# A change to a kernel

A Trainium2 kernel in Tile for eight cores. Each change is traced through the code before it is run; then its result is given, and at the end why.

## The inputs

From the reference program:

~~~python
kernel_name = 'mk_vit_tower_postln_d1_tok_img768_r4_d61e68'
~~~

The reference program's inputs, by name, type and shape, before any split over the cores:

~~~text
x: bfloat16 [64, 224, 224, 3]
L0_tok_W: bfloat16 [192, 768]
L0_tok_b: bfloat16 [192]
L0_tok_cls_token: bfloat16 [1, 1, 192]
L0_tok_pos_embed: bfloat16 [1, 197, 192]
L0_attn_w_in: bfloat16 [768, 192]
L0_attn_w_conv: bfloat16 [384, 1, 4]
L0_attn_w_xproj: bfloat16 [33, 384]
L0_attn_w_dt: bfloat16 [384, 1]
L0_attn_b_dt: bfloat16 [384]
L0_attn_a_log: bfloat16 [384, 16]
L0_attn_d_param: bfloat16 [384]
L0_attn_w_out: bfloat16 [192, 384]
L0_ffn_W_qkv: bfloat16 [576, 192]
L0_ffn_b_qkv: bfloat16 [576]
L0_ffn_W_gate: bfloat16 [8, 192]
L0_ffn_b_gate: bfloat16 [8]
L0_ffn_A: bfloat16 [8, 16, 192]
L0_ffn_B_lora: bfloat16 [8, 576, 16]
L0_ffn_W_proj: bfloat16 [192, 192]
L0_ffn_b_proj: bfloat16 [192]
~~~

## The kernel

This version passes the check below.

~~~python
from concourse import mybir
BF = mybir.dt.bfloat16
F32 = mybir.dt.float32
F16 = mybir.dt.float16
F32R = mybir.dt.float32r
AL = mybir.AluOpType
AF = mybir.ActivationFunctionType
AX = mybir.AxisListType
NIMG = 8
T = 197
TP = 198
KA, KB = 116, 82
SHIFT = 24.0
QS = (0, 98)
KW = (98, 99)
def input_shard_spec():
    return {"x": (("core_a", "core_b", "hbm"), None, None, None)}
def kernel(tc, ins, outs):
    nc = tc.nc
    out = outs[0]
    mm, tr = nc.tensor.matmul, nc.tensor.transpose
    V, S, G = nc.vector, nc.scalar, nc.gpsimd
    from contextlib import ExitStack
    with ExitStack() as st:
        cp = st.enter_context(tc.sbuf_pool(name="cp", bufs=1))
        wk = st.enter_context(tc.sbuf_pool(name="wk", bufs=2))
        w4 = st.enter_context(tc.sbuf_pool(name="w4", bufs=4))
        pu = st.enter_context(tc.psum_pool(name="pu", bufs=2))
        py = st.enter_context(tc.psum_pool(name="py", bufs=1))
        pm = st.enter_context(tc.psum_pool(name="pm", bufs=3))
        ld_cm = tc.sbuf_pool(name="ld", bufs=1)
        ld = ld_cm.__enter__()
        def psf(p, n):
            t = pm.tile([128, 512], F32, name="mm", tag="mm")
            return t[:p, :n]
        def psb(p, n):
            t = pm.tile([128, 1024], BF, name="mb", tag="mm")
            return t[:p, :n]
        def psh(p, n):
            t = pm.tile([128, 1024], F16, name="mh", tag="mm")
            return t[:p, :n]
        x = ins["x"]
        xts = {}
        def load_x(b):
            for h in range(2):
                t = wk.tile([98, 768], BF, name="xt", tag="xt", bufs=4)
                src = x[b, h * 112:(h + 1) * 112, :, :].rearrange("(i r) (j w) c -> i j r (w c)", r=16, w=16)
                for i in range(7):
                    nc.sync.dma_start(out=t[i * 14:(i + 1) * 14, :].rearrange("p (r q) -> p r q", r=16), in_=src[i])
                xts[b, h] = t
        wtok = ld.tile([96, 2, 768], BF, name="wtok")
        nc.sync.dma_start(out=wtok[:], in_=ins["L0_tok_W"].rearrange("(m p) k -> p m k", p=96))
        load_x(0)
        pos = ld.tile([99, 2, 192], BF, name="pos")
        for h in range(2):
            nc.gpsimd.dma_start(out=pos[:, h, :], in_=ins["L0_tok_pos_embed"][0, QS[h]:QS[h] + 99, :])
        tokb = ld.tile([96, 2], BF, name="tokb")
        nc.gpsimd.dma_start(out=tokb[:], in_=ins["L0_tok_b"].rearrange("(m p) -> p m", p=96))
        clsT = ld.tile([96, 2], BF, name="clsT")
        nc.gpsimd.dma_start(out=clsT[:], in_=ins["L0_tok_cls_token"][0, 0, :].rearrange("(m p) -> p m", p=96))
        win = ld.tile([128, 6, 192], BF, name="win")
        nc.sync.dma_start(out=win[:], in_=ins["L0_attn_w_in"].rearrange("(j p) k -> p j k", p=128))
        wcv = ld.tile([128, 3, 4], BF, name="wcv")
        nc.sync.dma_start(out=wcv[:], in_=ins["L0_attn_w_conv"].rearrange("(j p) o k -> p j (o k)", p=128))
        wxp = ld.tile([33, 384], BF, name="wxp")
        nc.sync.dma_start(out=wxp[:], in_=ins["L0_attn_w_xproj"][:, :])
        wdtb = ld.tile([128, 3], BF, name="wdtb")
        nc.sync.dma_start(out=wdtb[:], in_=ins["L0_attn_w_dt"].rearrange("(j p) o -> p (j o)", p=128))
        bdt = cp.tile([128, 3], BF, name="bdt")
        nc.sync.dma_start(out=bdt[:], in_=ins["L0_attn_b_dt"].rearrange("(j p) -> p j", p=128))
        alog = ld.tile([128, 3, 16], BF, name="alog")
        nc.sync.dma_start(out=alog[:], in_=ins["L0_attn_a_log"].rearrange("(j p) n -> p j n", p=128))
        dpar = ld.tile([128, 3], BF, name="dpar")
        nc.sync.dma_start(out=dpar[:], in_=ins["L0_attn_d_param"].rearrange("(j p) -> p j", p=128))
        load_x(1)
        wout = ld.tile([96, 2, 384], BF, name="wout")
        nc.sync.dma_start(out=wout[:], in_=ins["L0_attn_w_out"].rearrange("(m p) k -> p m k", p=96))
        wqkv = ld.tile([96, 6, 192], BF, name="wqkv")
        nc.sync.dma_start(out=wqkv[:], in_=ins["L0_ffn_W_qkv"].rearrange("(m p) k -> p m k", p=96))
        wg = ld.tile([8, 192], BF, name="wg")
        nc.sync.dma_start(out=wg[:], in_=ins["L0_ffn_W_gate"][:, :])
        la = ld.tile([128, 192], BF, name="la")
        nc.sync.dma_start(out=la[:], in_=ins["L0_ffn_A"].rearrange("n r d -> (n r) d"))
        lb = ld.tile([96, 6, 8, 16], BF, name="lb")
        for j in range(6):
            nc.sync.dma_start(out=lb[:, j], in_=ins["L0_ffn_B_lora"][:, j * 96:(j + 1) * 96, :].rearrange("n p r -> p n r"))
        wpj = ld.tile([96, 2, 192], BF, name="wpj")
        nc.sync.dma_start(out=wpj[:], in_=ins["L0_ffn_W_proj"].rearrange("(m p) k -> p m k", p=96))
        ones = ld.tile([128, 128], BF, name="ones")
        V.memset(ones[:], 1.0)
        ident = cp.tile([128, 128], BF, name="ident")
        G.affine_select(out=ident[:], in_=ones[:], pattern=[[-1, 128]], compare_op=AL.is_equal, fill=0.0, base=0, channel_multiplier=1)
        identf = cp.tile([128, 128], F32, name="identf")
        V.tensor_copy(identf[:], ident[:])
        identh = cp.tile([128, 128], F16, name="identh")
        V.tensor_copy(identh[:], ident[:])
        identr = cp.tile([128, 128], F32R, name="identr")
        V.tensor_copy(identr[:], ident[:])
        identc = cp.tile([128, 96], BF, name="identc")
        V.memset(identc[96:128], 0.0)
        V.tensor_copy(identc[:96], ident[:96, :96])
        mhalf = cp.tile([128, 2], F32, name="mhalf")
        V.memset(mhalf[:], -0.5)
        sht = cp.tile([128, 1], F32, name="sht")
        V.memset(sht[:], -SHIFT)
        wtr = ld.tile([96, 2, 768], BF, name="wtr")
        for m in range(2):
            eng = V if m == 0 else G
            eng.tensor_copy(wtr[:, m].rearrange("p (q c) -> p c q", c=3), wtok[:, m].rearrange("p (c q) -> p c q", c=3))
        wtT = cp.tile([128, 6, 192], BF, name="wtT")
        for g in range(2):
            ps = psb(128, 576)
            for kk in range(3):
                for m in range(2):
                    k = g * 3 + kk
                    tr(ps[:, kk * 192 + m * 96: kk * 192 + m * 96 + 96], wtr[:, m, k * 128:(k + 1) * 128], ident[:96, :96])
            S.copy(wtT[:, g * 3:(g + 1) * 3, :].rearrange("p a b -> p (a b)"), ps)
        posT = cp.tile([96, 2, T], F32, name="posT")
        ps = psb(96, 400).rearrange("p (m t) -> p m t", m=2)
        for m in range(2):
            for h in range(2):
                tr(ps[:, m, QS[h]:QS[h] + KW[h]], pos[:KW[h], h, m * 96:(m + 1) * 96], ident[:KW[h], :KW[h]])
        tokbf = cp.tile([96, 2], F32, name="tokbf")
        V.tensor_copy(tokbf[:], tokb[:])
        for m in range(2):
            V.tensor_scalar(posT[:, m, 1:], ps[:, m, 1:T], tokbf[:, m:m + 1], None, op0=AL.add)
            V.tensor_tensor(posT[:, m, 0:1], ps[:, m, 0:1], clsT[:, m:m + 1], op=AL.add)
        wcvf = ld.tile([128, 3, 4], F32, name="wcvf")
        V.tensor_copy(wcvf[:], wcv[:])
        dgC = cp.tile([128, 3, 4, 128], F32R, name="dgC")
        for j in range(3):
            for k in range(4):
                G.tensor_scalar(dgC[:, j, k, :], ident[:], wcvf[:, j, k:k + 1], 0.5, op0=AL.mult, op1=AL.mult)
        wiT = cp.tile([128, 2, 768], BF, name="wiT")
        G.memset(wiT[96:128], 0.0)
        for m in range(2):
            ps = psb(96, 768)
            for j in range(6):
                tr(ps[:, j * 128:(j + 1) * 128], win[:, j, m * 96:(m + 1) * 96], ident[:])
            S.copy(wiT[:96, m, 0:384], ps[:, 0:384])
            S.mul(wiT[:96, m, 384:768], ps[:, 384:768], 0.5)
        wdt = cp.tile([128, 3], F32, name="wdt")
        V.tensor_copy(wdt[:], wdtb[:])
        onesh = cp.tile([33, 128], F16, name="onesh")
        V.memset(onesh[:], 1.0)
        wxf = cp.tile([128, 3, 80], F32R, name="wxf")
        V.tensor_scalar(wxf[:], ones[:, 0:80].unsqueeze(1).to_broadcast([128, 3, 80]), 0.0, None, op0=AL.mult)
        ps = psb(128, 108).rearrange("p (j k) -> p j k", j=3)
        for j in range(3):
            tr(ps[:, j, :33], wxp[:, j * 128:(j + 1) * 128], ident[:33, :33])
        V.tensor_copy(wxf[:, :, 32:33], ps[:, :, 0:1])
        V.tensor_copy(wxf[:, :, 0:16], ps[:, :, 1:17])
        V.tensor_copy(wxf[:, :, 64:80], ps[:, :, 17:33])
        amat = cp.tile([128, 3, 16], F32, name="amat")
        S.activation(amat[:], alog[:], AF.Exp)
        V.tensor_scalar(amat[:], amat[:], -1.0, None, op0=AL.mult)
        dparf = cp.tile([128, 3], F32, name="dparf")
        V.tensor_copy(dparf[:], dpar[:])
        dgD = cp.tile([128, 3, 128], F32R, name="dgD")
        for j in range(3):
            V.tensor_scalar(dgD[:, j, :], ident[:], dparf[:, j:j + 1], None, op0=AL.mult)
        xT = [cp.tile([128, 6, 2, T], BF, name=f"xT{p}") for p in range(1)]
        ab = [cp.tile([128, 2, 4, TP], F32, name=f"ab{p}") for p in range(3)]
        h1T = [cp.tile([128, 2, T], F16, name=f"h1T{p}") for p in range(3)]
        for t in xT:
            G.memset(t[:, :, :, 0:1], 0.0)
        for t in ab:
            G.memset(t[:, :, :, 0:1], 0.0)
        for t in h1T:
            G.memset(t[96:128], 0.0)
            G.memset(t[96:97], 1.0)
        hhs = [cp.tile([128, 2, 2, TP], BF, name=f"hh{p}") for p in range(3)]
        hls = [cp.tile([128, 2, 2, TP], BF, name=f"hl{p}") for p in range(3)]
        for t in hhs + hls:
            G.memset(t[:, :, :, T:], 0.0)
            G.memset(t[96:128], 0.0)
        x0r = [cp.tile([128, 2, 4 + TP], F32R, name=f"x0r{p}") for p in range(2)]
        for t in x0r:
            V.tensor_scalar(t[:, :, 0:4], ones[:, 0:8].rearrange("p (a b) -> p a b", a=2), 0.0, None, op0=AL.mult)
        Mp = [[cp.tile([128, 16, k], F16, name=f"M{p}{k}") for k in (KA, KB)] for p in range(4)]
        dTp = [cp.tile([128, 4, 384], F16, name=f"dT{p}") for p in range(2)]
        for a, b in Mp:
            G.memset(a[96:128], 0.0)
            V.memset(b[64:128], 0.0)
        for t in dTp:
            G.memset(t[64:128], 0.0)
        W = {}
        PE, ACT, DVE, POOL = range(4)
        free_at = [0.0] * 4
        ends = {}
        banks = [0.0] * 3
        LAT = 130.0
        def B(eng, cost, after=None, al=0, fr=0, tag=None, lag=0.0):
            return (eng, cost, after, al, fr, tag, lag)
        class Stream:
            def __init__(self, gen, bonus=0.0):
                self.gen, self.bonus, self.prev, self.held = gen, bonus, (0.0, -1), 0
                self.spec = next(gen)
            def start(self):
                eng, cost, after, al, fr, tag, lag = self.spec
                t = free_at[eng]
                if after is None:
                    t = max(t, self.prev[0] + (LAT if self.prev[1] != eng else 60.0))
                else:
                    for k in after:
                        if k is None:
                            t = max(t, self.prev[0] + (LAT if self.prev[1] != eng else 60.0))
                        elif k not in ends:
                            return None
                        else:
                            e = ends[k]
                            t = max(t, e[0] + (LAT if e[1] != eng else 60.0))
                if al and not fr:
                    if not banks:
                        return None
                    t = max(t, min(banks) + LAT)
                elif al and not banks:
                    return None
                return t
            def go(self, t):
                eng, cost, after, al, fr, tag, lag = self.spec
                if al:
                    banks.remove(min(banks))
                end = t + cost
                free_at[eng] = end
                self.prev = (end, eng)
                if fr:
                    banks.append(end)
                if tag is not None:
                    ends[tag] = (end + lag, eng)
                self.spec = next(self.gen, None)
        def schedule(streams):
            while streams:
                best = None
                for q in streams:
                    t = q.start()
                    if t is not None and (best is None or t - q.bonus < best[0]):
                        best = (t - q.bonus, t, q)
                best[2].go(best[1])
                streams = [q for q in streams if q.spec is not None]
        def late_setup():
            yield B(ACT, 900, al=1, fr=1)
            woT = cp.tile([128, 3, 192], F32R, name="woT")
            ps = psb(128, 576).rearrange("p (j k) -> p j k", j=3)
            for j in range(3):
                for m in range(2):
                    tr(ps[:, j, m * 96:(m + 1) * 96], wout[:, m, j * 128:(j + 1) * 128], ident[:96, :96])
            S.copy(woT[:], ps)
            W["woT"] = woT
            yield B(ACT, 900, al=1, fr=1)
            wq = cp.tile([128, 2, 2, 12, 32], BF, name="wq")
            wv = cp.tile([128, 2, 12, 17], BF, name="wv")
            G.memset(wq[:], 0.0)
            G.memset(wv[:], 0.0)
            G.memset(wv[96:97, 1, :, 16:17], 1.0)
            blq = cp.tile([128, 2, 12, 32], BF, name="blq")
            blv = cp.tile([128, 12, 17], BF, name="blv")
            G.memset(blq[:], 0.0)
            G.memset(blv[:], 0.0)
            bq = ins["L0_ffn_b_qkv"]
            for i in range(2):
                nc.sync.dma_start(out=wq[96:97, 1, i, :, 0:16], in_=bq[i * 192:(i + 1) * 192].rearrange("(o h c) -> o h c", o=1, c=16))
            nc.sync.dma_start(out=wv[96:97, 1, :, 0:16], in_=bq[384:576].rearrange("(o h c) -> o h c", o=1, c=16))
            for i in range(3):
                ps = psb(96, 384).rearrange("p (m k) -> p m k", m=2)
                for m in range(2):
                    for jj in range(2):
                        tr(ps[:, m, jj * 96:(jj + 1) * 96], wqkv[:, i * 2 + jj, m * 96:(m + 1) * 96], ident[:96, :96])
                src = ps.rearrange("p m (h c) -> p m h c", c=16)
                if i < 2:
                    for m in range(2):
                        S.copy(wq[:96, m, i, :, 0:16], src[:, m])
                else:
                    for m in range(2):
                        S.copy(wv[:96, m, :, 0:16], src[:, m])
                ps = psb(128, 192)
                for jj in range(2):
                    tr(ps[:, jj * 96:(jj + 1) * 96], lb[:, i * 2 + jj].rearrange("p n r -> p (n r)"), ident[:96, :96])
                src = ps.rearrange("p (h c) -> p h c", c=16)
                dst = blq[:, i, :, 0:16] if i < 2 else blv[:, :, 0:16]
                S.mul(dst, src, 2.0)
                yield B(ACT, 900, al=1, fr=1)
            wga = cp.tile([128, 2, 136], BF, name="wga")
            G.memset(wga[96:128], 0.0)
            nc.sync.dma_start(out=wga[96:97, 1, 0:8], in_=ins["L0_ffn_b_gate"].rearrange("(o n) -> o n", o=1))
            ps = psb(96, 272).rearrange("p (m k) -> p m k", m=2)
            for m in range(2):
                tr(ps[:, m, 0:8], wg[:, m * 96:(m + 1) * 96], ident[:8, :8])
                tr(ps[:, m, 8:136], la[:, m * 96:(m + 1) * 96], ident[:])
            S.copy(wga[:96], ps)
            yield B(ACT, 900, al=1, fr=1)
            wpT = cp.tile([96, 2, 192], BF, name="wpT")
            ps = psb(96, 384).rearrange("p (m k) -> p m k", m=2)
            for m in range(2):
                for j in range(2):
                    tr(ps[:, m, j * 96:(j + 1) * 96], wpj[:, j, m * 96:(m + 1) * 96], ident[:96, :96])
            S.copy(wpT[:], ps)
            rI = cp.tile([128, 192], BF, name="rI")
            G.memset(rI[96:128], 0.0)
            G.memset(rI[:96, 0:96], 0.0)
            G.tensor_copy(rI[:96, 96:192], ident[:96, :96])
            nc.sync.dma_start(out=rI[96:97, :], in_=ins["L0_ffn_b_proj"].rearrange("(o n) -> o n", o=1))
            W.update(wq=wq, wv=wv, blq=blq, blv=blv, wga=wga, wpT=wpT, rI=rI)
            yield B(ACT, 900, al=1, fr=1)
        def fl(ap):
            return ap.rearrange("p b t -> p (b t)")
        def front(p, r):
            first = [("U", 24 * (p - 1))] if p > 0 else []
            if p > 2:
                first.append(("op", 2 * (p - 3) + 1))
            for bb in range(2):
                for h in range(2):
                    xt = xts[2 * p + bb, h]
                    yield B(PE, 300, after=first, al=1)
                    ps = psb(128, 588).rearrange("p (k t) -> p k t", k=6)
                    for k in range(6):
                        tr(ps[:, k, :], xt[:, k * 128:(k + 1) * 128], ident[:98, :98])
                    yield B(ACT, 541, fr=1)
                    S.copy(xT[0][:, :, bb, 1 + h * 98:1 + h * 98 + 98], ps)
            if p < 3:
                load_x(2 * p + 2)
                load_x(2 * p + 3)
            hh, hl = hhs[p % 3], hls[p % 3]
            r.update(hh=hh, hl=hl)
            hf, pss = [], []
            for m in range(2):
                yield B(PE, 1020, al=1)
                ps = psf(96, 394)
                for k in range(6):
                    mm(ps, wtT[:, k, m * 96:(m + 1) * 96], xT[0][:, k].rearrange("p b t -> p (b t)"), start=(k == 0), stop=(k == 5))
                yield B(DVE, 480, fr=1, tag=("hf", p, m))
                f = wk.tile([96, 2, T], F32, name="hf", tag="th", bufs=2)
                V.tensor_tensor(f[:], ps.rearrange("p (b t) -> p b t", b=2), posT[:, m:m + 1, :].to_broadcast([96, 2, T]), op=AL.add)
                yield B(ACT, 422)
                S.copy(hh[:96, m, :, 0:T], f[:])
                yield B(POOL, 883)
                G.tensor_tensor(hl[:96, m, :, 0:T], f[:], hh[:96, m, :, 0:T], op=AL.subtract)
            yield from mamba_in(p, r)
        def inproj(r, c):
            ps = psf(128, 2 * TP)
            i = 0
            for t in (r["hh"], r["hl"]):
                for m in range(2):
                    mm(ps, wiT[:, m, c * 128:(c + 1) * 128], fl(t[:, m]), start=(i == 0), stop=(i == 3))
                    i += 1
            return ps
        def zgate(p, r):
            r["zs"] = [None] * 3
            for j in range(3):
                yield B(PE, 670, after=[None, ("U", 24 * p)] + ([("yz", p - 1, j)] if p > 0 else []), al=1)
                ps = inproj(r, 3 + j)
                yield B(ACT, 381)
                th = wk.tile([128, 2 * TP], F32, name="tz", tag="tz", bufs=1)
                S.activation(th[:], ps, AF.Tanh)
                yield B(DVE, 480, fr=1, tag=("zs", p, j))
                zs = wk.tile([128, 2, TP], F32, name="zs", tag="zs", bufs=3)
                V.scalar_tensor_tensor(fl(zs[:]), th[:], 1.0, ps, op0=AL.add, op1=AL.mult)
                r["zs"][j] = zs
        def mamba_in(p, r):
            xs = [None] * 3
            for j in range(3):
                yield B(PE, 670, al=1)
                ps = inproj(r, j)
                yield B(ACT, 381, fr=1)
                S.copy(x0r[j % 2][:, :, 4:], ps.rearrange("p (b t) -> p b t", b=2))
                yield B(PE, 670, al=1)
                ps = psf(128, 2 * TP)
                for k in range(4):
                    mm(ps, dgC[:, j, k, :], x0r[j % 2][:, :, 1 + k:1 + k + TP], start=(k == 0), stop=(k == 3))
                yield B(ACT, 381, after=[None] + ([("Y", 24 * (p - 1) + 16)] if p > 0 and j == 2 and False else []))
                th = wk.tile([128, 2 * TP], F32, name="th", tag="th", bufs=2)
                S.activation(th[:], ps, AF.Tanh)
                yield B(DVE, 480, fr=1)
                xs[j] = wk.tile([128, 2, TP], F32R, name="xs", tag="xs", bufs=5)
                V.scalar_tensor_tensor(fl(xs[j][:]), th[:], 1.0, ps, op0=AL.add, op1=AL.mult)
            yield B(PE, 510, al=1)
            ps = psf(80, 2 * TP)
            for j in range(3):
                mm(ps, wxf[:, j, :], fl(xs[j][:]), start=(j == 0), stop=(j == 2))
            yield B(ACT, 381, fr=1, tag=("cbc", p), lag=6000.0)
            pj = wk.tile([80, 2, TP], F16, name="pj", tag="pj")
            S.copy(fl(pj[:]), ps)
            scr = nc.dram_tensor(f"cscr{p}", [2, 16, TP], F16)
            nc.sync.dma_start(out=scr[:, :, :].rearrange("b n t -> n b t"), in_=pj[64:80])
            cbcs = []
            for bb in range(2):
                cbc = wk.tile([128, 16, TP], F16, name="cbc", tag="cbc", bufs=4)
                nc.sync.dma_start(out=cbc[:].rearrange("p n t -> p (n t)"),
                                  in_=scr[bb:bb + 1].rearrange("o n t -> o (n t)").to_broadcast([128, 16 * TP]))
                cbcs.append(cbc)
            yield B(PE, 200, al=1)
            bps = psh(KA, 64).rearrange("p (i b n) -> p i b n", n=16, b=2)
            bT = wk.tile([KA, 2, 2, 16], F16, name="bT", tag="bT")
            for bb in range(2):
                tr(bps[:, 0, bb, :], pj[0:16, bb, 0:KA], identh[:16, :16])
                tr(bps[:KB, 1, bb, :], pj[0:16, bb, KA:TP], identh[:16, :16])
            yield B(DVE, 160, fr=1, tag=("bT", p))
            V.tensor_copy(bT[:, 0], bps[:, 0])
            V.tensor_copy(bT[:KB, 1], bps[:KB, 1])
            r["bT"] = bT
            yield B(PE, 170, al=1)
            ps = psf(128, 2 * TP)
            mm(ps, onesh[32:33, :], fl(pj[32:33]), start=True, stop=True)
            yield B(ACT, 4100, after=[None] + ([("exp", 12 * (p - 1) + 7)] if p > 0 else []), fr=1)
            dt = [wk.tile([128, 2, TP], F32, name="dt", tag="dt", bufs=4) for _ in range(3)]
            for j in range(3):
                S.activation(fl(dt[j][:]), ps, AF.Softplus, scale=wdt[:, j:j + 1], bias=bdt[:, j:j + 1])
            r["dt"] = dt
            yield B(DVE, 1450)
            dtx = wk.tile([128, 3, 2, TP], F16, name="dtx", tag="dtx", bufs=1)
            for j in range(3):
                V.tensor_tensor(fl(dtx[:, j]), fl(dt[j][:]), fl(xs[j][:]), op=AL.mult)
            dT = dTp[p % 2]
            for bb in range(2):
                for i, (o, k) in enumerate(((0, KA), (KA, KB))):
                    yield B(PE, 200, al=1)
                    ps = psh(k, 384)
                    for j in range(3):
                        tr(ps[:, j * 128:(j + 1) * 128], dtx[:, j, bb, o:o + k], identh[:])
                    yield B(ACT, 371, fr=1, tag=("dT", p, bb, i))
                    S.copy(dT[:k, 2 * bb + i, :], ps)
            r.update(xs=xs, cbc=cbcs, dT=dT)
        def diags(p, r):
            r["M"] = [[None] * 2 for _ in range(2)]
            for bb in range(2):
                for i, k in enumerate((KA, KB)):
                    yield B(POOL, 1800 if i == 0 else 1330, after=[None, ("bT", p)], tag=("M", p, bb, i))
                    bT = r["bT"]
                    Mt = Mp[(2 * p + bb) % 4][i]
                    G.affine_select(out=Mt[:k], in_=bT[:k, i, bb].unsqueeze(2).to_broadcast([k, 16, k]),
                                    pattern=[[0, 16], [-1, k]], compare_op=AL.is_equal, fill=0.0, base=0, channel_multiplier=1)
                    r["M"][bb][i] = Mt
        N = 96
        def dec(g):
            p, q = divmod(g, 24)
            j, q = divmod(q, 8)
            return p, j, q // 2, q % 2
        ub, hb, yb = {}, {}, {}
        def exps():
            for k in range(N // 2):
                p, j, nq, _ = dec(2 * k)
                for n in range(4):
                    yield B(ACT, 515, after=[None, ("dT", p, 0, 0)] + ([("scan", 2 * (k - 3) + 1)] if k > 2 else []), tag=("exp", k))
                    S.activation(ab[k % 3][:, :, n, 1:], res[p]["dt"][j][:, :, 1:], AF.Exp, scale=amat[:, j, 4 * nq + n:4 * nq + n + 1])
        def us():
            for g in range(N):
                p, j, nq, bb = dec(g)
                yield B(PE, 400, after=[("dT", p, 1, 1), ("M", p, bb, 1)] + ([("scan", g - 2)] if g > 1 else []), tag=("U", g))
                r = res[p]
                u = pu.tile([128, 1024], F32, name="u")
                MA, MB = r["M"][bb]
                la_ = r["dT"][:, bb * 2, j * 128:(j + 1) * 128]
                lb_ = r["dT"][:, bb * 2 + 1, j * 128:(j + 1) * 128]
                n0 = nq * 4
                uv = u[:, 0:4 * TP].rearrange("p (s t) -> p s t", t=TP)
                mm(uv[:, 0:3, 0:KA], la_, MA[:, n0:n0 + 3, :], start=True, stop=True)
                mm(uv[:, 3, 0:KA], la_, MA[:, n0 + 3, :], start=True, stop=True)
                mm(uv[:, 0:2, KA:], lb_, MB[:, n0:n0 + 2, :], start=True, stop=True)
                mm(uv[:, 2:4, KA:], lb_, MB[:, n0 + 2:n0 + 4, :], start=True, stop=True)
                ub[g] = u
        def scans():
            for g in range(N):
                yield B(DVE, 1700, after=[None, ("U", g), ("exp", g // 2)] + ([("Y", g - 4)] if g > 3 else []), tag=("scan", g))
                H = w4.tile([128, 4, TP], F32R, name="H", bufs=4)
                V.tensor_tensor_scan(H[:].rearrange("p s t -> p (s t)"), ab[(g // 2) % 3][:, g % 2].rearrange("p s t -> p (s t)"),
                                     ub.pop(g)[:, 0:4 * TP], 0.0, op0=AL.mult, op1=AL.add)
                hb[g] = H
        def mults():
            for g in range(N):
                p, j, nq, bb = dec(g)
                yield B(POOL, 1640, after=[None, ("scan", g), ("cbc", p)], tag=("mult", g))
                H = hb[g]
                G.tensor_tensor(H[:], H[:], res[p]["cbc"][bb][:, 4 * nq:4 * nq + 4, :], op=AL.mult)
        def ys():
            for g in range(N):
                p, j, nq, bb = dec(g)
                new = nq == 0 and bb == 0
                last = nq == 3 and bb == 1
                yield B(PE, 430 + 170 * new, after=[None, ("mult", g)], tag=("Y", g))
                H = hb.pop(g)
                if new:
                    yps = py.tile([128, 512], F32, name="yps")
                    mm(yps[:, :2 * TP], dgD[:, j, :], fl(res[p]["xs"][j][:]), start=True, stop=False)
                for s in range(4):
                    mm(yps[:, bb * TP:(bb + 1) * TP], identr[:], H[:, s, :], start=False, stop=(last and s == 3))
                if last:
                    yield B(DVE, 480, after=[None, ("zs", p, j)] + ([("op", 2 * p - 1), ("op", 2 * p - 2)] if p > 0 and j == 0 else []), tag=("yz", p, j))
                    if j == 0:
                        res[p]["yz"] = wk.tile([128, 3, 2, TP], F32R, name="yz", tag="yz", bufs=1)
                    V.tensor_tensor(fl(res[p]["yz"][:, j]), yps[:, :2 * TP], fl(res[p]["zs"][j][:]), op=AL.mult)
        def lnorm(ps, dst, box):
            yield B(ACT, 371, fr=1)
            hs = at.tile([99, 2, 192], F32, name="hs", tag="hs")
            dst = hs if dst is None else dst
            box.append(hs)
            S.copy(hs[:], ps)
            yield B(DVE, 900)
            stt = w4.tile([99, 2, 6], F32, name="stt")
            mv = w4.tile([99, 2, 2], F32, name="mv")
            rs = w4.tile([99, 2], F32, name="rs")
            for h in range(2):
                V.bn_stats(stt[:, h, :], hs[:, h, :])
            for h in range(2):
                V.bn_aggr(mv[:, h, :], stt[:, h, :])
            yield B(POOL, 950)
            G.tensor_scalar(rs[:], mv[:, :, 1], 1e-5, None, op0=AL.add)
            G.tensor_tensor(rs[:], rs[:], mhalf[:99], op=AL.pow)
            yield B(DVE, 580)
            for h in range(2):
                V.tensor_scalar(dst[:, h, :], hs[:, h, :], mv[:, h, 0:1], rs[:, h:h + 1], op0=AL.subtract, op1=AL.mult)
        def transp(src, dt_, idn):
            t = pm.tile([128, 512 if dt_ == F32 else 1024], dt_, name="mt", tag="mm")
            ps = t[:96, :400].rearrange("p (m t) -> p m t", m=2)
            for m in range(2):
                for h in range(2):
                    tr(ps[:, m, QS[h]:QS[h] + KW[h]], src[:KW[h], h, m * 96:(m + 1) * 96], idn[:KW[h], :KW[h]])
            return ps[:, :, :T]
        pools = {}
        def attn(b):
            nonlocal at
            p, bb = divmod(b, 2)
            yield B(PE, 1700, after=[("yz", p, 2), "setup"] + ([("send", b - 2)] if b > 1 else []), al=1, tag=("op", b))
            if at is None:
                ld_cm.__exit__(None, None, None)
                at = st.enter_context(tc.sbuf_pool(name="at", bufs=2, reuse_waits="tile"))
            r = res[p]
            yz = r["yz"]
            ps = psf(99, 384).rearrange("p (h e) -> p h e", h=2)
            for h in range(2):
                for j in range(3):
                    mm(ps[:, h, :], yz[:, j, bb, QS[h]:QS[h] + 99], W["woT"][:, j, :], start=(j == 0), stop=False)
                for m in range(2):
                    for i, t in enumerate((r["hh"], r["hl"])):
                        mm(ps[:, h, m * 96:(m + 1) * 96], t[:, m, bb, QS[h]:QS[h] + 99], ident[:, :96], start=False, stop=(m == 1 and i == 1))
            box = []
            yield from lnorm(ps, None, box)
            h1 = box[0]
            hT1 = h1T[b % 3]
            yield B(PE, 700, after=[None] + ([("proj", b - 3)] if b > 2 else []), al=1)
            ps = transp(h1, F32, identf)
            yield B(ACT, 379)
            S.copy(hT1[:96], ps)
            yield B(DVE, 480, fr=1)
            hL = at.tile([96, 2, T], F16, name="hL", tag="hL")
            V.tensor_tensor(hL[:], ps, hT1[:96], op=AL.subtract)
            yield B(PE, 400, al=1)
            ps = psf(99, 272).rearrange("p (h e) -> p h e", h=2)
            for h in range(2):
                for m in range(2):
                    mm(ps[:, h, :], hT1[:, m, QS[h]:QS[h] + 99], W["wga"][:, m, :], start=(m == 0), stop=False)
                for m in range(2):
                    mm(ps[:, h, 0:8], hL[:, m, QS[h]:QS[h] + 99], W["wga"][:96, m, 0:8], start=False, stop=(m == 1))
            yield B(ACT, 278, fr=1)
            gl = at.tile([99, 2, 136], F32, name="gl", tag="gl")
            S.copy(gl[:], ps)
            yield B(DVE, 370)
            mx = w4.tile([99, 2, 8], F32, name="mx")
            for h in range(2):
                V.max(mx[:, h, :], gl[:, h, 0:8])
            ex = w4.tile([99, 2, 8], F32, name="ex")
            V.tensor_tensor(ex[:], gl[:, :, 0:8], mx[:, :, 0:1].to_broadcast([99, 2, 8]), op=AL.subtract)
            yield B(ACT, 107)
            S.activation(ex[:], ex[:], AF.Exp)
            yield B(DVE, 1300)
            sm = w4.tile([99, 2, 1], F32, name="sm")
            mk = w4.tile([99, 2, 8], F32, name="mk")
            V.tensor_tensor(mk[:], gl[:, :, 0:8], mx[:, :, 1:2].to_broadcast([99, 2, 8]), op=AL.is_ge)
            V.reduce_sum(sm[:], ex[:], axis=AX.X)
            V.tensor_tensor(mk[:], mk[:], ex[:], op=AL.mult)
            V.reciprocal(sm[:], sm[:])
            V.tensor_tensor(mk[:], mk[:], sm[:].to_broadcast([99, 2, 8]), op=AL.mult)
            ad = at.tile([99, 2, 128], F16, name="ad", tag="ad")
            for h in range(2):
                V.tensor_tensor(ad[:, h].rearrange("p (n r) -> p n r", r=16), gl[:, h, 8:136].rearrange("p (n r) -> p n r", r=16),
                                mk[:, h, :].unsqueeze(2).to_broadcast([99, 8, 16]), op=AL.mult)
            yield B(PE, 110, al=1)
            ps = psh(128, 200)
            for h in range(2):
                tr(ps[:, QS[h]:QS[h] + KW[h]], ad[:KW[h], h, :], identh[:KW[h], :KW[h]])
            yield B(ACT, 215, fr=1, tag=("ad", b))
            adT = at.tile([128, T], F16, name="adT", tag="adT")
            S.copy(adT[:], ps[:, :T])
            yield B(PE, 550, al=1)
            ps = psf(99, 408).rearrange("p (h e) -> p h e", h=2)
            for h in range(2):
                for m in range(2):
                    mm(ps[:, h, :], hT1[:, m, QS[h]:QS[h] + 99], W["wv"][:, m].rearrange("p h c -> p (h c)"), start=(m == 0), stop=False)
                mm(ps[:, h, :], adT[:, QS[h]:QS[h] + 99], W["blv"][:].rearrange("p h c -> p (h c)"), start=False, stop=True)
            yield B(ACT, 391, fr=1)
            v = at.tile([99, 2, 12, 17], F16, name="v", tag="v")
            S.copy(v[:].rearrange("p h a c -> p h (a c)"), ps)
            qk = at.tile([128, 3, 2, T], F16, name="qk", tag="qk")
            on = at.tile([99, 2, 12, 16], F16, name="on", tag="on")
            for g in range(3):
                yield B(PE, 520, after=[("ad", b)], al=1)
                ps = psf(128, 394).rearrange("p (i t) -> p i t", i=2)
                for i in range(2):
                    for m in range(2):
                        mm(ps[:, i, :], W["wq"][:, m, i, 4 * g:4 * g + 4].rearrange("p h c -> p (h c)"), hT1[:, m, :], start=(m == 0), stop=False)
                    mm(ps[:, i, :], W["blq"][:, i, 4 * g:4 * g + 4].rearrange("p h c -> p (h c)"), adT[:], start=False, stop=True)
                yield B(ACT, 379, fr=1, tag=("qk", b, g))
                S.copy(qk[:, g], ps)
                P = w4.tile([99, 4, 2, T], BF, name="P", bufs=3)
                for jj in range(4):
                    yield B(PE, 180, after=[("qk", b, g)], al=1)
                    ps = psf(99, 394).rearrange("p (k t) -> p k t", k=2)
                    for kh in range(2):
                        mm(ps[:, kh, :], qk[32 * jj:32 * jj + 32, g, 1, QS[kh]:QS[kh] + 99], qk[32 * jj:32 * jj + 32, g, 0, :], start=True, stop=True)
                    yield B(ACT, 473, fr=1)
                    S.activation(P[:, jj], ps, AF.Exp, bias=sht[:99], scale=0.25)
                yield B(PE, 700, al=1)
                O = pm.tile([128, 512], F32, name="O", tag="mm")
                Ov = O[:99, :136].rearrange("p (h a c) -> p h a c", h=2, c=17)
                for jj in range(4):
                    for qh in range(2):
                        for kh in range(2):
                            mm(Ov[:, qh, jj, :], P[:KW[kh], jj, kh, QS[qh]:QS[qh] + 99], v[:KW[kh], kh, 4 * g + jj, :], start=(kh == 0), stop=(kh == 1))
                yield B(DVE, 450, fr=1)
                rl = w4.tile([99, 2, 4, 1], F32, name="rl")
                V.reciprocal(rl[:], Ov[:, :, :, 16:17])
                V.tensor_tensor(on[:, :, 4 * g:4 * g + 4, :], Ov[:, :, :, 0:16], rl[:].to_broadcast([99, 2, 4, 16]), op=AL.mult)
            yield B(PE, 180, al=1)
            ps = transp(on[:].rearrange("p h a c -> p h (a c)"), F16, identh)
            yield B(ACT, 379, fr=1)
            oT = at.tile([96, 2, T], F16, name="oT", tag="oT")
            S.copy(oT[:], ps)
            yield B(PE, 600, al=1, tag=("proj", b))
            ps = psf(99, 384).rearrange("p (h e) -> p h e", h=2)
            for h in range(2):
                mm(ps[:, h, :], hT1[:, 1, QS[h]:QS[h] + 99], W["rI"][:], start=True, stop=False)
                for m in range(2):
                    mm(ps[:, h, :], oT[:, m, QS[h]:QS[h] + 99], W["wpT"][:, m, :], start=False, stop=False)
                mm(ps[:, h, 0:96], hT1[:, 0, QS[h]:QS[h] + 99], identc[:], start=False, stop=True)
            mine = at.tile([99, 2, 192], BF, name="mine", tag="mine")
            yield from lnorm(ps, mine, [])
            yield B(POOL, 100, after=[None] + ([("send", b - 1)] if b else []), lag=1500.0, tag=("ready", b))
            every = at.tile([99, 8, 384], BF, name="every", tag="every", bufs=1)
            with tc.collective(replica_groups=[list(range(8))], shared_outs=[every[:]], sems=1) as cc:
                yield B(POOL, 150, after=[("ready", b)], lag=9000.0, tag=("send", b))
                (recv,) = cc.sems
                cc.remote_dma_broadcast_einops(every[:], mine[:].rearrange("p h e -> p (h e)"), remote_sem=recv, repeat="R p f -> S p R f")
                cc.wait_inc(recv, 16, acquire=[every[:]])
            ev = every[:].rearrange("p r (h e) -> p r h e", h=2)
            ov = out.rearrange("(r b) t e -> t r b e", b=8)
            for h in range(2):
                nc.sync.dma_start(out=ov[QS[h]:QS[h] + KW[h], :, b, :], in_=ev[:KW[h], :, h, :])
        at = None
        res = [dict() for _ in range(4)]
        def setup():
            yield from late_setup()
            ends["setup"] = (free_at[ACT], ACT)
        def chain(f):
            for p in range(4):
                yield from f(p, res[p])
        ET = mybir.EngineType
        with tc.manual_schedule(engines={ET.PE, ET.Activation, ET.DVE, ET.Pool}):
            schedule([Stream(scans(), 600.0), Stream(us(), 600.0), Stream(exps(), 200.0), Stream(mults(), 400.0), Stream(ys(), 300.0),
                      Stream(chain(front), 200.0), Stream(chain(zgate), 100.0), Stream(chain(diags), 100.0), Stream(setup(), -1500.0)]
                     + [Stream(attn(b), 0.0 - b) for b in range(8)])
~~~

## The check

Each version is built for the chip and then run in the instruction-level simulator with its race detector on. The run must end, and the outputs must be finite and agree with the reference within bounds. A version can fail by a data race, a semaphore race, a deadlock, NaN or inf, wrong values, a read of memory that it has not written, or a refusal by the build. The simulator fills memory that was never written with NaN and refuses most reads of bytes that still belong to an earlier tile. Tile gives a tile its slot at its first write; tiles of one tag take their slots in the order in which the code first writes them, while other ready work may be reordered; a deadlock over slots is found when the kernel is built.

## Change 1, to the kernel above

~~~diff
--- before.py
+++ after.py
@@ -190,9 +190,12 @@
         ends = {}
         banks = [0.0] * 3
         LAT = 130.0
+        WIN = 50.0
         def B(eng, cost, after=None, al=0, fr=0, tag=None, lag=0.0):
             return (eng, cost, after, al, fr, tag, lag)
         class Stream:
+            def __lt__(self, o):
+                return False
             def __init__(self, gen, bonus=0.0):
                 self.gen, self.bonus, self.prev, self.held = gen, bonus, (0.0, -1), 0
                 self.spec = next(gen)
@@ -231,11 +234,11 @@
                 self.spec = next(self.gen, None)
         def schedule(streams):
             while streams:
-                best = None
-                for q in streams:
-                    t = q.start()
-                    if t is not None and (best is None or t - q.bonus < best[0]):
-                        best = (t - q.bonus, t, q)
+                ready = [(q.start(), q) for q in streams]
+                ready = [(t, q) for t, q in ready if t is not None]
+                t0, q0 = min(ready, key=lambda v: v[0])
+                best = max((q.bonus, -t, q) for t, q in ready if t <= t0 + WIN and q.spec[0] == q0.spec[0])
+                best = (0, -best[1], best[2])
                 best[2].go(best[1])
                 streams = [q for q in streams if q.spec is not None]
         def late_setup():
@@ -519,7 +522,7 @@
         def attn(b):
             nonlocal at
             p, bb = divmod(b, 2)
-            yield B(PE, 1700, after=[("yz", p, 2), "setup"] + ([("send", b - 2)] if b > 1 else []), al=1, tag=("op", b))
+            yield B(PE, 1700, after=[("yz", p, 2), "setup"] + ([("sent", b - 2)] if b > 1 else []), al=1, tag=("op", b))
             if at is None:
                 ld_cm.__exit__(None, None, None)
                 at = st.enter_context(tc.sbuf_pool(name="at", bufs=2, reuse_waits="tile"))
@@ -640,6 +643,7 @@
                 (recv,) = cc.sems
                 cc.remote_dma_broadcast_einops(every[:], mine[:].rearrange("p h e -> p (h e)"), remote_sem=recv, repeat="R p f -> S p R f")
                 cc.wait_inc(recv, 16, acquire=[every[:]])
+                ends["sent", b] = (free_at[POOL], POOL)
             ev = every[:].rearrange("p r (h e) -> p r h e", h=2)
             ov = out.rearrange("(r b) t e -> t r b e", b=8)
             for h in range(2):
@@ -654,6 +658,6 @@
                 yield from f(p, res[p])
         ET = mybir.EngineType
         with tc.manual_schedule(engines={ET.PE, ET.Activation, ET.DVE, ET.Pool}):
-            schedule([Stream(scans(), 600.0), Stream(us(), 600.0), Stream(exps(), 200.0), Stream(mults(), 400.0), Stream(ys(), 300.0),
-                      Stream(chain(front), 200.0), Stream(chain(zgate), 100.0), Stream(chain(diags), 100.0), Stream(setup(), -1500.0)]
-                     + [Stream(attn(b), 0.0 - b) for b in range(8)])
+            schedule([Stream(scans(), 3), Stream(us(), 8), Stream(exps(), 2), Stream(mults(), 4), Stream(ys(), 3),
+                      Stream(chain(front), 9), Stream(chain(zgate), 5), Stream(chain(diags), 7), Stream(setup(), 6)]
+                     + [Stream(attn(b), 8 - 0.1 * b) for b in range(8)])
~~~

### Trace

1. Diff, in order.
 - `WIN = 50.0` and `__lt__`: a constant, and a comparison for ties in `max`.
 - `schedule`: the old pick was the least `t - q.bonus`. The new one takes the least `t`, then the highest bonus among streams on the same engine within 50.
 - `attn`: the start of `op` b waits for key `("sent", b - 2)` instead of `("send", b - 2)`. `ends["sent", b]` is written after `cc.wait_inc`. Pool `at`, tag `every` and semaphore `recv` are involved.
 - Stream bonuses: scans 3, us 8, exps 2, mults 4, ys 3, front 9, zgate 5, diags 7, setup 6, attn 8 - 0.1b. No shape or index changes. The emission order on PE, ACT, DVE and Pool does.

2. Does the new Python run? `max((q.bonus, -t, q) ...)` compares `q` only when bonus and t are equal, and `__lt__` answers that. `q0` itself always satisfies the filter, so the `max` is never empty. `best = (0, -best[1], best[2])` restores t. The key `ends["sent", b]` is the tuple `("sent", b)`. These parts hold.

3. Could `ready` come up empty, all three `banks` held? Most holders free theirs with a `None` dependency only. The exception is Softplus in `mamba_in`, which holds one bank while awaiting `("exp", 12 * (p - 1) + 7)`. Exps, scans and U need no `pm` bank, and two banks remain for zgate and attn. Closed.

4. Is the `sent` key available and safe? `go` for `send` sets `free_at` and then runs the broadcast, `wait_inc` and the assignment in one `next`. It lacks the 9000 lag, so attn(b+2) may be emitted earlier, but still after send b. `h1T[b % 3]` keeps `("proj", b - 3)`, and collectives stay serial through `("send", b - 1)` on `ready`. The semaphore's use is unchanged.

5. Does setup at bonus 6 run ahead of its sources? It reads `ld` tiles loaded before the schedule, and `ends["setup"]` is still set after the last piece, so `ld_cm.__exit__` comes after every `ld` read. Closed.

6. Which order rests on virtual time rather than on a key? `exps` yields four times per k, each with `tag=("exp", k)`, and each writes one n: `ab[k % 3][:, :, n, 1:]`. `ends` holds the key from n=0 on. `scans` waits on `("exp", g // 2)` and reads all four n through `ab[(g // 2) % 3][:, g % 2]`. Nothing forces n=1..3 to be emitted before the scan; only the pick order does. If the scan is emitted first, dependency tracking sees a read before a write and adds no wait for the later write.

7. How did the old order hold? On ACT, exps had 200 and the earlier list position, front 200, zgate 100, attn 0 or less. Exps won ties and ran up to three k ahead. Now exps has 2, the lowest bonus of all, and another stream ready at `free_at[ACT]` beats it. An exps block also starts at its own end + 60, outside the window of 50, so any ACT work waiting at that end goes first.

8. Hand run for k=0, with E the end of `("dT", 0, 0, 0)`. n0 runs E+60 to 575; dT copies at 575, 1461 and 2347 interleave with n1 (946) and n2 (1832). The last dT ends at 2718 and n3 runs to 3233. U(0) ends at 2848+400=3248, so scan 0 starts at 3378. All four n precede it. k=0 is right.

9. Hand run for k=1. n0 is 3293–3808 and n1 3868–4383. U(0) has released `front(1)` and `zgate(0)`. U(1) takes PE to 3648, a front transpose to 3948, zgate's inproj to 4618. Front's first `S.copy` to `xT` (541) is waiting, so ACT gives it 4383–4924, then zgate's Tanh (381) to 5305. Front's transposes wait only for `first`, so they are emitted back on PE, and the next three copies are ready as ACT falls free: about 5846, 6387 and 6928. Only then does n2 start, 6928–7443; n3 would start at 7503.

10. Scan 2 (the first trip of k=1): scan 0 ends 5078, scan 1 runs 5138–6838. U(2) is done near 5618. `("exp", 1)` has been present since n0. Zgate's DVE block takes 6838–7318, and scan 2 is a candidate at about 7318–7450, moved a little by the updated tag of n2 (7443+130=7573 once n2 has run). That last value needs a correction: with n2's end at 7443, scan 2 waits to 7573, so n3 at 7503 can just go first if no other ACT block is waiting at 7443. If front or zgate takes ACT at 7443, n3 moves past 7573 and scan 2 is emitted first.

11. Is that margin kept elsewhere? The scan trails the newest emitted n by only 130, while n+1 trails by 60 when ACT is idle and by 107 to 4100, mostly 371 or more, when anything waits. Front, zgate and later two attn streams (each with twelve 473 Exp blocks) keep ACT contested, and the three-k lead is spent. Middle trip: Softplus (4100) in `front(1)` outranks exps too. A scan emitted before n=1..3 somewhere is thus very likely.

12. What does such a scan read? For k<3, columns 1.. of that n in `ab` were never written (only `G.memset(t[:, :, :, 0:1], 0.0)`), so those bytes hold the NaN fill. For k≥3 they are finite old factors, giving wrong values.

13. A slot risk also: `dt` has `bufs=4`, and Softplus waits on `("exp", 12 * (p - 1) + 7)`, present after n0. With 9 against 2, at equal t Softplus would precede n1..3, which read the dt slot its third tile needs, on the same ACT queue: a cycle. It needs front already waiting when exp 7 starts. Front(1) arrives near 28000 by estimate, and exp 7 near 21500, so it probably misses, though not certainly.

14. Weighing: the incomplete tag combined with exps at the bottom is the main fault, likely first in the early k with unwritten `ab`. The dt cycle, if reached, would show earlier, at the build. The forecast is failure by NaN, with deadlock and stale finite values next.

Verdict before the run: it produces NaN or inf (chance of passing: 20 in 100).

### Result

The version deadlocked.

~~~text
concourse.bass_interp.DeadlockException: Deadlock detected!
Tile dt_1744 (needed by I-1747, InstActivation from kernel.py::410) is waiting for a slot of tag 'dt' (without tag= or offset=, a tile's tag is its name) of pool 'wk' (bufs=4); all of that tag's slots are held by dt_1015, dt_1016, dt_1742, dt_1743.
Tile mm_1784 (needed by I-1785, InstMatmult from kernel.py::611) is waiting for a slot of tag 'mm' (without tag= or offset=, a tile's tag is its name) of pool 'pm' (bufs=3); all of that tag's slots are held by mm_1727, mm_1732, mm_1739.
If the tiles on a line above must be live at the same time, raise bufs= for their tag or give some of them another tag.
Core 0, ins I-1777, InstTensorCopy from kernel.py::605 deadlocked waiting for instruction I-1747, InstActivation from kernel.py::410 to start in instruction I-1777
Core 0, ins I-1783, InstActivation from kernel.py::613 deadlocked waiting for instruction I-1777, InstTensorCopy from kernel.py::605 to start in instruction I-1783
Core 0, ins I-1786, InstMatmult from kernel.py::611 deadlocked waiting for instruction I-1785, InstMatmult from kernel.py::611 to start in instruction I-1786
Core 0, ins I-1788, InstMatmult from kernel.py::611 deadlocked waiting for instruction I-1777, InstTensorCopy from kernel.py::605 to complete in instruction I-1788
Core 0, ins I-1788, InstMatmult from kernel.py::611 deadlocked waiting for instruction I-1786, InstMatmult from kernel.py::611 to start in instruction I-1788
Core 0, ins I-1789, InstMatmult from kernel.py::611 deadlocked waiting for instruction I-1777, InstTensorCopy from kernel.py::605 to complete in instruction I-1789
Core 0, ins I-1790, InstActivation from kernel.py::613 deadlocked waiting for instruction I-1786, InstMa
~~~

## Trying a fix

Step 13 found this cycle. `dt_1744` is the third tile written by the Softplus I-1747; among the four holders, `dt_1015` is likely the previous pass's j = 1 tile, still needed by exps n=1..3 of k = 12(p-1)+7. Tagging only n=3 also mends the scan wait of step 6; both read one key.

~~~diff
--- before.py
+++ after.py
@@ -444,5 +444,5 @@
                 p, j, nq, _ = dec(2 * k)
                 for n in range(4):
-                    yield B(ACT, 515, after=[None, ("dT", p, 0, 0)] + ([("scan", 2 * (k - 3) + 1)] if k > 2 else []), tag=("exp", k))
+                    yield B(ACT, 515, after=[None, ("dT", p, 0, 0)] + ([("scan", 2 * (k - 3) + 1)] if k > 2 else []), tag=("exp", k) if n == 3 else None)
                     S.activation(ab[k % 3][:, :, n, 1:], res[p]["dt"][j][:, :, 1:], AF.Exp, scale=amat[:, j, 4 * nq + n:4 * nq + n + 1])
         def us():
~~~

The key now appears only when all four exps of a k are emitted, so neither Softplus nor a scan can precede them. Exps need no bank, so the longer wait cannot empty the ready list. The remaining risk is another order that rests on time: the `xs` tag has five slots and its wait on Y is disabled by `and False`, so a starved scan could come after a later `xs` write. The front's long chain before that write makes a pass more likely. Chance of passing: 77 in 100.

The patched version passed the check.

The run confirms the repair: the `dt` deadlock is gone and no other fault appeared, though the patched version was not run on a chip. The patch cures the fault for the check. It gives up only emitting Softplus or a scan between the four exps of its k; the new pick rule, bonuses and `sent` key stay. The `xs` slots still rest on virtual time; a `("Y", 24 * (p - 1))` key before the j=2 write would close that.

## Why change 1 failed

A completion key must be set by the last instruction it stands for, unless the pick order itself keeps the others ahead of what waits on the key: a write that reuses a slot, emitted ahead of that slot's readers on one in-order queue, can never start. The rule comes from the code and the message. In the first kernel exps and front both had bonus 200; each n moved the tag on, and the strict `<` kept exps, earlier in the list.

On a chip. The build stops while the instructions are being ordered, so no program exists and nothing reaches a chip.

The trace in hindsight. Step 13 had the exact cycle and dismissed it: "Front(1) arrives near 28000 by estimate, and exp 7 near 21500, so it probably misses". Neither number was derived, and only p=1 was tried. The gate recurs at k=19 and k=31, and the message points past p=1: attention was already being emitted, which needs `("yz", 0, 2)` and so k=11. Nor must front wait before exp 7 starts: becoming ready any time before n=3 is emitted can be enough. Step 13 did compare 9 with 2 at equal t; carrying that to every p would have shown that only the arrival time, and no key, kept Softplus behind n=3.

Step 14 then ranked NaN first although it noted itself that the cycle shows at the build, which precedes any simulated value.

The fault of steps 6 to 12, a scan emitted before n=1..3 of its k, is a real gap in the keys, but the build stopped before any run could show whether it occurred. The times of steps 9 and 10 do not hold together: step 9 has front's next three copies ready whenever ACT falls free, but `front` yields each copy before its next transpose, and by step 10 U(2) holds PE to about 5618. The third transpose then ends near 5918 and its copy is ready near 6048, so n2 would take ACT at 5846, not at 6928. The patched version lacks the gap, since the key now follows n=3. Step 3 closed bank exhaustion correctly as regards Python's emission; the held `mm` banks are a consequence.

To carry over. When a change reorders a hand-written schedule, check that each completion key is set by the last of the instructions it stands for. Test every rotating slot's gate for each trip, with the new priorities at equal start times.
